# A change to a kernel

A Trainium2 kernel in raw Bass. Each change is traced through the code before it is run; then its result is given, and at the end why.

## The inputs

The reference program's inputs, by name, type and shape:

~~~text
L0_attn_input_embeddings: float32 [8, 256, 128]
L0_attn_token_ids: int32 [2, 256]
L0_attn_w_qkv: float32 [384, 128]
L0_attn_b_qkv: float32 [384]
L0_attn_w_out: float32 [128, 128]
L0_attn_b_out: float32 [128]
L0_ffn_fc1_A: float32 [32, 128, 64]
L0_ffn_fc1_B: float32 [32, 64, 512]
L0_ffn_fc2_A: float32 [32, 512, 64]
L0_ffn_fc2_B: float32 [32, 64, 128]
L0_ffn_fc1_logits: float32 [32]
L0_ffn_fc2_logits: float32 [32]
~~~

## The kernel

This version passes the check below.

~~~python
from contextlib import ExitStack
import concourse.bass as bass
from concourse import mybir
F32 = mybir.dt.float32
F32R = mybir.dt.float32r
BF16 = mybir.dt.bfloat16
ALU = mybir.AluOpType
ACT = mybir.ActivationFunctionType
AX = mybir.AxisListType
P = 128
B, S, D = 8, 256, 128
H, HD = 16, 8
WIN = 16
HALO = WIN // 2
QB = 32
KW = QB + WIN
NQ = 4
BLOCKS = S // QB
HALF = BLOCKS // 2
NWIN = BLOCKS + 1
XW = NWIN * QB
TILES = S // P
F = 512
FI = F // P
NP, R = 32, 64
CH = NP * R // P
CB = 2 * CH // B
MID = CH // CB
KK = P // R
GT = 4
GROUPS = B * TILES // GT
EPS = 1e-5
SCALE = float(HD) ** -0.5
def block_kernel(nc, x, xt, w_qk_t, w_v_t, b_qkv, w_out_t, b_out, narrow, wide, lg1, lg2, eye, band, qmask, out):
    x_v = x.rearrange("b (t p) d -> p (b t) d", p=P)
    out_v = out.rearrange("b (t p) d -> p (b t) d", p=P)
    narrow_v = narrow.rearrange("(c p) d -> p c d", p=P)
    wide_v = wide.rearrange("(c p) f -> p c f", p=P)
    with ExitStack() as ctx:
        def sb(name, shape, dt=F32):
            return ctx.enter_context(nc.sbuf_tensor(name, shape, dt))
        def sem(name):
            return ctx.enter_context(nc.semaphore(name))
        ident = sb("ident", [P, P])
        ident_bf = sb("ident_bf", [P, P], BF16)
        band_f = sb("band_f", [P, 3, KW])
        band_bf = sb("band_bf", [P, 3, NQ, KW], BF16)
        qm = sb("qm", [P, NQ])
        wqkT = sb("wqkT", [P, 2, D])
        wvT = sb("wvT", [P, NQ, NQ * HD])
        woutT = sb("woutT", [P, D])
        bqkv = sb("bqkv", [P, 3])
        bqm = sb("bqm", [P, NQ])
        bout = sb("bout", [P, D])
        row_bias = sb("row_bias", [P, D])
        xT = sb("xT", [P, XW])
        qx = sb("qx", [P, BLOCKS, NQ, QB])
        kx = sb("kx", [P, NQ, S + WIN])
        vx = sb("vx", [P, NWIN, NQ, NQ, HD + 1])
        top = sb("top", [P, 2, HALF * NQ])
        pr = sb("pr", [P, 2, HALF * NQ, 2 * QB])
        pT = sb("pT", [P, 2, HALF, NQ, 2, QB])
        rden = sb("rden", [P, BLOCKS * NQ])
        cx = sb("cx", [P, BLOCKS, NQ * HD])
        cT = sb("cT", [P, BLOCKS, QB])
        z = sb("z", [P, TILES, D])
        stats = sb("stats", [P, TILES, 6])
        mv = sb("mv", [P, TILES, 2])
        rstd = sb("rstd", [P, TILES])
        x1 = sb("x1", [P, TILES, D])
        xr = sb("xr", [P, B * TILES, D])
        x1_all = sb("x1_all", [P, B * TILES, D])
        x1h = sb("x1h", [P, B * S], F32R)
        x1l = sb("x1l", [P, B * S], F32R)
        lg = sb("lg", [P, 2, NP])
        lmax = sb("lmax", [P, 2])
        lsh = sb("lsh", [P, 2, NP])
        lexp = sb("lexp", [P, 2, NP])
        lsum = sb("lsum", [P, 2])
        linv = sb("linv", [P, 2])
        wcol = sb("wcol", [P, 2 * CH])
        nar = sb("nar", [P, 2 * CH, D])
        narw = sb("narw", [P, CB, D])
        wid = sb("wid", [P, 2 * CH, F])
        w1h = sb("w1h", [P, F], F32R)
        w1l = sb("w1l", [P, F], F32R)
        w2t = sb("w2t", [P, F])
        w2 = sb("w2", [P, FI, D])
        hT = sb("hT", [P, FI, GT * P])
        zz = sb("zz", [P, GT, D])
        stats2 = sb("stats2", [P, GT, 6])
        mv2 = sb("mv2", [P, GT, 2])
        rstd2 = sb("rstd2", [P, GT])
        yo = sb("yo", [P, GT, D])
        warm = sb("warm", [P, 1])
        epsc = sb("epsc", [P, GT])
        halfc = sb("halfc", [P, GT])
        ps = ctx.enter_context(nc.psum_tensor("ps", [P, 8, 512], F32))
        def scores_ps(u):
            return ps[:, 2 * u:2 * u + 2, 0:2 * NQ * KW]
        qk_ps = ps[:, 4, :]
        yt_ps = ps[:, 5, 0:S]
        v_ps = ps[:, 6, 0:NWIN * NQ * HD]
        C0 = NWIN * NQ * HD
        cx_ps = ps[:, 5:7, C0:C0 + HALF * NQ * (HD + 1)]
        w_ps = ps[:, 7, :]
        w2_ps = ps[:, 4, :]
        h_ps = [ps[:, 0, :], ps[:, 1, :], ps[:, 2, :], ps[:, 3, :]]
        ff_ps = ps[:, 6, :]
        fl_ps = [ps[:, 4 + t, 0:D] for t in range(GT)]
        x_loaded = sem("x_loaded")
        wqk_loaded = sem("wqk_loaded")
        wv_loaded = sem("wv_loaded")
        wout_loaded = sem("wout_loaded")
        resid_loaded = sem("resid_loaded")
        ident_loaded = sem("ident_loaded")
        band_loaded = sem("band_loaded")
        biases_loaded = sem("biases_loaded")
        logits_loaded = sem("logits_loaded")
        bout_loaded = sem("bout_loaded")
        parts_loaded = [sem(f"parts_loaded{n}") for n in range(2)]
        stored = sem("stored")
        xT_cleared = sem("xT_cleared")
        cleared = sem("cleared")
        vx_cleared = sem("vx_cleared")
        consts_made = sem("consts_made")
        warmed = sem("warmed")
        bqm_made = sem("bqm_made")
        rowb_ready = sem("rowb_ready")
        rowb_made = sem("rowb_made")
        lg_step = sem("lg_step")
        lg_exp = sem("lg_exp")
        wcol_made = sem("wcol_made")
        x_biased = sem("x_biased")
        qk_ready = sem("qk_ready")
        qk_placed = sem("qk_placed")
        v_ready = sem("v_ready")
        v_placed = sem("v_placed")
        scored = sem("scored")
        max_found = sem("max_found")
        shifted = sem("shifted")
        exp_done = sem("exp_done")
        p_turned = sem("p_turned")
        attended = sem("attended")
        den_inverted = sem("den_inverted")
        normalised = sem("normalised")
        cx_turned = sem("cx_turned")
        y_ready = sem("y_ready")
        z_added = sem("z_added")
        stats_made = sem("stats_made")
        mv_made = sem("mv_made")
        rstd_made = sem("rstd_made")
        x1_made = sem("x1_made")
        x1_kept = sem("x1_kept")
        x1_turned = sem("x1_turned")
        x1T_copied = sem("x1T_copied")
        x1T_split = sem("x1T_split")
        narrow_scaled = sem("narrow_scaled")
        composed = sem("composed")
        w1_copied = sem("w1_copied")
        w1_split = sem("w1_split")
        w2t_copied = sem("w2t_copied")
        w2_ready = sem("w2_ready")
        w2_copied = sem("w2_copied")
        h_ready = sem("h_ready")
        h_done = sem("h_done")
        ff_ready = sem("ff_ready")
        tile_ready = sem("tile_ready")
        zz_made = sem("zz_made")
        stats2_made = sem("stats2_made")
        mv2_made = sem("mv2_made")
        rstd2_made = sem("rstd2_made")
        yo_made = sem("yo_made")
        block = ctx.enter_context(nc.Block())
        def over_batches(eng, batch):
            batch(0, first=True)
            batch(1)
            with eng.Fori(2, MID) as b:
                batch(b)
            batch(MID, mid=True)
            with eng.Fori(MID + 1, B - 1) as b:
                batch(b)
            batch(B - 1, last=True)
        @block.sync
        def _(sp):
            sp.dma_start(wqkT[:, :, :], w_qk_t.rearrange("d (n m) -> d n m", n=2)).then_inc(wqk_loaded, 16)
            sp.wait_ge(xT_cleared, 1)
            sp.dma_start(xT[:, HALO:HALO + S], xt[:, 0, :]).then_inc(x_loaded, 16)
            sp.dma_start(wvT[:, :, :], w_v_t.rearrange("d (u e) -> d u e", u=NQ)).then_inc(wv_loaded, 16)
            sp.dma_start(band_f[:, :, :], band).then_inc(band_loaded, 16)
            sp.dma_start(woutT[:, :], w_out_t).then_inc(wout_loaded, 16)
            def load_parts(b):
                cs = bass.ds(b * CB, CB)
                if not (isinstance(b, int) and b == 0):
                    for n in range(2):
                        sp.wait_ge(parts_loaded[n], 16 * b)
                sp.dma_start(nar[:, cs, :], narrow_v[:, cs, :]).then_inc(parts_loaded[0], 16)
                sp.dma_start(wid[:, cs, :], wide_v[:, cs, :]).then_inc(parts_loaded[1], 16)
            load_parts(0)
            sp.dma_start(xr[:, :, :], x_v).then_inc(resid_loaded, 16)
            def batch(b, first=False, mid=False, last=False):
                if not last:
                    sp.wait_ge(v_ready, b + 1)
                    sp.dma_start(xT[:, HALO:HALO + S], xt[:, bass.ds(b + 1, 1), :].rearrange("d a s -> d (a s)"))\
                      .then_inc(x_loaded, 16)
                    load_parts(b + 1)
            over_batches(sp, batch)
            with sp.Fori(0, GROUPS - 1) as g:
                sp.wait_ge(yo_made, GT * (g + 1))
                sp.dma_start(out_v[:, bass.ds(g * GT, GT), :], yo[:, :, :]).then_inc(stored, 16)
            for t in range(0, GT, 2):
                sp.wait_ge(yo_made, GT * (GROUPS - 1) + t + 2)
                sp.dma_start(out_v[:, (GROUPS - 1) * GT + t:(GROUPS - 1) * GT + t + 2, :], yo[:, t:t + 2, :])\
                  .then_inc(stored, 16)
            sp.wait_ge(stored, 16 * (GROUPS + 1))
        @block.tensor
        def _(pe):
            def project(b):
                pe.wait_ge(x_loaded, 16 * (b + 1))
                for n in range(2):
                    mm = pe.matmul(qk_ps[:, n * S:(n + 1) * S], wqkT[:, n, :], xT[:, HALO:HALO + S],
                                   start=True, stop=True)
                mm.then_inc(qk_ready, 1)
            def values(b):
                if not (isinstance(b, int) and b == 0):
                    pe.wait_ge(v_placed, NQ * b)
                for m in range(NWIN):
                    for u in range(NQ):
                        mm = pe.matmul(v_ps[QB * u:QB * (u + 1), m * NQ * HD:(m + 1) * NQ * HD],
                                       xT[:, m * QB:(m + 1) * QB], wvT[:, u, :], start=True, stop=True)
                mm.then_inc(v_ready, 1)
            def scores(b):
                pe.wait_ge(qk_placed, 8 * (b + 1))
                for u in range(2):
                    for n in range(HALF):
                        m = u * HALF + n
                        o = scores_ps(u)[:, n // 2, (n % 2) * NQ * KW:(n % 2 + 1) * NQ * KW]
                        kind = 0 if m == 0 else 2 if m == BLOCKS - 1 else 1
                        pe.matmul(o, qx[:, m, :, :], kx[:, :, m * QB:m * QB + KW],
                                  start=True, stop=False)
                        mm = pe.matmul(o, ident_bf[:, :], band_bf[:, kind, :, :], start=False, stop=True)
                        if n % 2 == 1:
                            mm.then_inc(scored, 1)
            def attend(b):
                pe.wait_ge(v_placed, 4 * (b + 1))
                if not (isinstance(b, int) and b == 0):
                    pe.wait_ge(z_added, b)
                for u in range(2):
                    for n in range(HALF):
                        if n == 0:
                            pe.wait_ge(p_turned, 3 * b + u + 1)
                        if u == 1 and n == 2:
                            pe.wait_ge(p_turned, 3 * b + 3)
                        m = u * HALF + n
                        for j in range(NQ):
                            o = cx_ps[QB * j:QB * (j + 1), u, n * NQ * (HD + 1):(n + 1) * NQ * (HD + 1)]
                            for w in range(2):
                                mm = pe.matmul(o, pT[:, u, n, j, w, :], vx[:, m + w, j, :, :],
                                               start=(w == 0), stop=(w == 1))
                mm.then_inc(attended, 1)
            def project_out(b):
                if not (isinstance(b, int) and b == 0):
                    pe.wait_ge(x1T_split, b)
                pe.wait_ge(cx_turned, b + 1)
                for t in range(TILES):
                    mm = pe.matmul(yt_ps[:, t * D:(t + 1) * D], cT[:, t * HALF:(t + 1) * HALF, :],
                                   woutT[:, :], start=True, stop=True)
                mm.then_inc(y_ready, 1)
            def turn_x1(b):
                if not (isinstance(b, int) and b == B - 1):
                    pe.wait_ge(normalised, b + 2)
                pe.wait_ge(x1_made, 2 * b + 2)
                for t in range(TILES):
                    mm = pe.transpose(yt_ps[:, t * P:(t + 1) * P], x1[:, t, :], ident[:, :])
                mm.then_inc(x1_turned, 1)
            def compose(b, start=False, stop=False):
                pe.wait_ge(parts_loaded[1], 16 * (b + 1))
                pe.wait_ge(narrow_scaled, b + 1)
                for c in range(CB):
                    mm = pe.matmul(w_ps, narw[:, c, :],
                                   wid[:, bass.ds(b * CB + c, 1), :].rearrange("p a f -> p (a f)"),
                                   start=(start and c == 0), stop=(stop and c == CB - 1), skip_group_check=True)
                mm.then_inc(composed, 1)
            pe.wait_ge(wqk_loaded, 16)
            project(0)
            pe.wait_ge(wv_loaded, 16)
            values(0)
            pe.wait_ge(biases_loaded, 32)
            pe.wait_ge(wout_loaded, 16)
            pe.matmul(ps[:, 0, 0:D], bqkv[:, 2:3].broadcast_to([P, P]), woutT[:, :],
                      start=True, stop=True).then_inc(rowb_ready, 1)
            pe.wait_ge(ident_loaded, 16)
            pe.wait_ge(consts_made, 2)
            pe.wait_ge(cleared, 3)
            pe.wait_ge(rowb_made, 1)
            def batch(b, first=False, mid=False, last=False):
                scores(b)
                if not (isinstance(b, int) and b < 2):
                    turn_x1(b - 2)
                if not last:
                    project(b + 1)
                if mid:
                    pe.wait_ge(w1_split, 1)
                compose(b, start=(first or mid), stop=last)
                if not first:
                    project_out(b - 1)
                if not last:
                    values(b + 1)
                attend(b)
            over_batches(pe, batch)
            pe.wait_ge(w2t_copied, 1)
            for i in range(FI):
                mm = pe.transpose(w2_ps[:, i * D:(i + 1) * D], w2t[:, i * P:(i + 1) * P], ident[:, :])
            mm.then_inc(w2_ready, 1)
            def ff_in(g, i):
                f = slice(i * P, (i + 1) * P)
                tokens = bass.ds(g * GT * P, GT * P)
                pe.matmul(h_ps[i], w1h[:, f], x1h[:, tokens], start=True, stop=False)
                pe.matmul(h_ps[i], w1h[:, f], x1l[:, tokens], start=False, stop=False)
                pe.matmul(h_ps[i], w1l[:, f], x1h[:, tokens], start=False, stop=True).then_inc(h_ready, 1)
            def ff_out(g, i):
                pe.wait_ge(h_done, FI * g + i + 1)
                for t in range(GT):
                    mm = pe.matmul(ff_ps[:, t * D:(t + 1) * D], hT[:, i, t * P:(t + 1) * P], w2[:, i, :],
                                   start=(i == 0 and t == 0), stop=(i == FI - 1), skip_group_check=True)
                return mm
            def group(g):
                for i in range(FI):
                    ff_in(g, i)
                    if i == 1:
                        pe.wait_ge(zz_made, g)
                    if i >= 1:
                        ff_out(g, i - 1)
                ff_out(g, FI - 1).then_inc(ff_ready, 1)
            ff_in(0, 0)
            ff_in(0, 1)
            turn_x1(B - 2)
            ff_in(0, 2)
            project_out(B - 1)
            ff_in(0, 3)
            pe.wait_ge(w2_copied, 1)
            for i in range(FI):
                mm = ff_out(0, i)
            mm.then_inc(ff_ready, 1)
            turn_x1(B - 1)
            with pe.Fori(1, GROUPS - 1) as g:
                group(g)
            g = GROUPS - 1
            pe.wait_ge(x1T_split, B)
            pe.wait_ge(zz_made, g)
            def ff_tile(t, i):
                pe.wait_ge(h_done, FI * g + i + 1)
                return pe.matmul(fl_ps[t], hT[:, i, t * P:(t + 1) * P], w2[:, i, :],
                                 start=(i == 0), stop=(i == FI - 1))
            ff_in(g, 0)
            ff_in(g, 1)
            for i in range(2):
                ff_in(g, i + 2)
                for t in range(GT):
                    ff_tile(t, i)
            for t in range(GT):
                ff_tile(t, 2)
                ff_tile(t, 3).then_inc(tile_ready, 1)
        @block.scalar
        def _(act):
            act.dma_start(bqkv[:, :], b_qkv).then_inc(biases_loaded, 16)
            act.dma_start(qm[:, :], qmask).then_inc(biases_loaded, 16)
            act.wait_ge(xT_cleared, 1)
            act.activation(warm[:, :], xT[:, 0:1], ACT.Exp).then_inc(warmed, 1)
            act.dma_start(ident[:, :], eye).then_inc(ident_loaded, 16)
            act.dma_start(bout[:, :], b_out.rearrange("(a n) -> a n", a=1).broadcast_to([P, D]))\
               .then_inc(bout_loaded, 16)
            act.dma_start(lg[:, 0, :], lg1.rearrange("(a n) -> a n", a=1).broadcast_to([P, NP]))\
               .then_inc(logits_loaded, 16)
            act.dma_start(lg[:, 1, :], lg2.rearrange("(a n) -> a n", a=1).broadcast_to([P, NP]))\
               .then_inc(logits_loaded, 16)
            def place_qk(b):
                act.wait_ge(qk_ready, b + 1)
                for u in range(NQ):
                    act.activation(qx[:, :, u, :], qk_ps[:, 0:S].rearrange("p (m q) -> p m q", q=QB), ACT.Identity, bias=bqm[:, u:u + 1],
                                   scale=qm[:, u:u + 1]).then_inc(qk_placed, 1)
                for j in range(NQ):
                    r = slice(QB * j, QB * (j + 1))
                    act.activation(kx[r, j, HALO:HALO + S], qk_ps[r, S:2 * S], ACT.Identity,
                                   bias=bqkv[r, 1:2]).then_inc(qk_placed, 1)
            def place_v(b):
                act.wait_ge(v_ready, b + 1)
                for u in range(NQ):
                    r = slice(QB * u, QB * (u + 1))
                    act.activation(vx[r, :, :, u, 0:HD],
                                   v_ps[r, :].rearrange("p (m j d) -> p m j d", m=NWIN, j=NQ),
                                   ACT.Copy).then_inc(v_placed, 1)
            def exponentials(b, u):
                act.wait_ge(shifted, 2 * b + u + 1)
                act.activation(pr[:, u, :, 0:KW], pr[:, u, :, 0:KW], ACT.Exp).then_inc(exp_done, 1)
            def copy_x1T(b):
                act.wait_ge(x1_turned, b + 1)
                act.activation(x1h[:, bass.ds(b * S, S)], yt_ps, ACT.Copy).then_inc(x1T_copied, 1)
            act.wait_ge(cleared, 3)
            act.wait_ge(bqm_made, 1)
            place_qk(0)
            act.wait_ge(vx_cleared, 5)
            place_v(0)
            act.wait_ge(lg_step, 2)
            act.activation(lexp[:, :, :], lsh[:, :, :], ACT.Exp).then_inc(lg_exp, 1)
            def batch(b, first=False, mid=False, last=False):
                if mid:
                    act.wait_ge(composed, MID)
                    act.activation(w1h[:, :], w_ps, ACT.Copy).then_inc(w1_copied, 1)
                exponentials(b, 0)
                if not (isinstance(b, int) and b < 2):
                    copy_x1T(b - 2)
                exponentials(b, 1)
                if not last:
                    place_qk(b + 1)
                    act.wait_ge(normalised, b + 1)
                    place_v(b + 1)
            over_batches(act, batch)
            act.wait_ge(composed, B)
            act.activation(w2t[:, :], w_ps, ACT.Copy).then_inc(w2t_copied, 1)
            act.wait_ge(w2_ready, 1)
            act.activation(w2[:, :, :].rearrange("p i d -> p (i d)"), w2_ps, ACT.Copy).then_inc(w2_copied, 1)
            copy_x1T(B - 2)
            def gelu(g, first=False):
                for i in range(FI):
                    act.wait_ge(h_ready, FI * g + i + 1)
                    if i == 0 and not first:
                        act.wait_ge(ff_ready, g)
                    act.activation(hT[:, i, :], h_ps[i], ACT.Gelu_apprx_tanh).then_inc(h_done, 1)
            gelu(0, first=True)
            copy_x1T(B - 1)
            with act.Fori(1, GROUPS) as g:
                gelu(g)
        @block.vector
        def _(dve):
            dve.memset(xT[:, :], 0.0).then_inc(xT_cleared, 1)
            dve.memset(kx[:, :, :], 0.0).then_inc(cleared, 1)
            dve.memset(pr[:, 0, :, KW:], 0.0).then_inc(cleared, 1)
            dve.memset(pr[:, 1, :, KW:], 0.0).then_inc(cleared, 1)
            dve.wait_ge(vx_cleared, 1)
            for u in range(NQ):
                dve.memset(vx[QB * u:QB * (u + 1), :, :, u, HD], 1.0).then_inc(vx_cleared, 1)
            dve.wait_ge(biases_loaded, 32)
            dve.tensor_scalar(bqm[:, :], qm[:, :], bqkv[:, 0:1], None, ALU.mult).then_inc(bqm_made, 1)
            dve.wait_ge(band_loaded, 16)
            dve.tensor_copy(band_bf[:, :, :, :], band_f[:, :, :].unsqueeze(2).broadcast_to([P, 3, NQ, KW]))\
               .then_inc(consts_made, 1)
            dve.wait_ge(ident_loaded, 16)
            dve.tensor_copy(ident_bf[:, :], ident[:, :]).then_inc(consts_made, 1)
            dve.wait_ge(bout_loaded, 16)
            dve.wait_ge(rowb_ready, 1)
            dve.tensor_tensor(row_bias[:, :], ps[:, 0, 0:D], bout[:, :], ALU.add).then_inc(rowb_made, 1)
            def shift(b, u):
                s4 = scores_ps(u).rearrange("p c (g k) -> p c g k", k=KW)
                t3 = top[:, u, :].rearrange("p (c g) -> p c g", c=2)
                for c in range(2):
                    dve.wait_ge(scored, 4 * b + 2 * u + c + 1)
                    dve.tensor_reduce(t3[:, c, :], s4[:, c, :, :], AX.X, ALU.max).then_inc(max_found, 1)
                dve.wait_ge(max_found, 4 * b + 2 * u + 2)
                dve.tensor_tensor(pr[:, u, :, 0:KW].rearrange("p (c g) k -> p c g k", c=2), s4,
                                  t3.unsqueeze(3).broadcast_to([P, 2, HALF * NQ // 2, KW]),
                                  ALU.subtract).then_inc(shifted, 1)
            def add_residual(b):
                dve.wait_ge(y_ready, b + 1)
                dve.wait_ge(x_biased, b + 1)
                if not (isinstance(b, int) and b == 0):
                    dve.wait_ge(x1_made, 2 * b)
                dve.tensor_tensor(z[:, :, :], yt_ps.rearrange("p (t d) -> p t d", t=TILES),
                                  xr[:, bass.ds(b * TILES, TILES), :], ALU.add).then_inc(z_added, 1)
                dve.wait_ge(z_added, b + 1)
                for t in range(TILES):
                    dve.bn_stats(stats[:, t, :], z[:, t, :]).then_inc(stats_made, 1)
            def split_x1T(b):
                dve.wait_ge(x1T_copied, b + 1)
                s_ = bass.ds(b * S, S)
                dve.tensor_tensor(x1l[:, s_], yt_ps, x1h[:, s_], ALU.subtract).then_inc(x1T_split, 1)
            def moments(b):
                for t in range(TILES):
                    dve.bn_aggr(mv[:, t, :], stats[:, t, :]).then_inc(mv_made, 1)
            def turn_p(b, u, blocks=slice(0, HALF)):
                g = slice(blocks.start * NQ, blocks.stop * NQ)
                dve.wait_ge(exp_done, 2 * b + u + 1)
                dve.transpose(pT[:, u, blocks, :, :, :].rearrange("p n j w q -> p (n j w q)"),
                              pr[:, u, g, :].rearrange("p g k -> p (g k)")).then_inc(p_turned, 1)
            def normalise(b):
                c3 = cx_ps.rearrange("p a (g e) -> p a g e", e=HD + 1)
                dve.wait_ge(attended, b + 1)
                dve.reciprocal(rden[:, :].rearrange("p (a g) -> p a g", a=2), c3[:, :, :, HD]).then_inc(den_inverted, 1)
                dve.wait_ge(den_inverted, b + 1)
                dve.tensor_tensor(cx[:, :, :].rearrange("p (a m) (u d) -> p a (m u) d", a=2, u=NQ), c3[:, :, :, 0:HD],
                                  rden[:, :].rearrange("p (a g) -> p a g", a=2).unsqueeze(3)
                                  .broadcast_to([P, 2, HALF * NQ, HD]),
                                  ALU.mult).then_inc(normalised, 1)
                dve.wait_ge(normalised, b + 1)
                dve.transpose(cT[:, :, :].rearrange("p m q -> p (m q)"),
                              cx[:, :, :].rearrange("p m e -> p (m e)")).then_inc(cx_turned, 1)
            def batch(b, first=False, mid=False, last=False):
                shift(b, 0)
                if mid:
                    dve.wait_ge(w1_copied, 1)
                    dve.tensor_tensor(w1l[:, :], w_ps, w1h[:, :], ALU.subtract).then_inc(w1_split, 1)
                shift(b, 1)
                if not (isinstance(b, int) and b < 2):
                    split_x1T(b - 2)
                turn_p(b, 0)
                turn_p(b, 1, slice(0, HALF // 2))
                if not first:
                    add_residual(b - 1)
                    dve.wait_ge(stats_made, TILES * b)
                turn_p(b, 1, slice(HALF // 2, HALF))
                if not first:
                    moments(b - 1)
                normalise(b)
            dve.wait_ge(logits_loaded, 32)
            dve.tensor_reduce(lmax[:, :], lg[:, :, :], AX.X, ALU.max).then_inc(lg_step, 1)
            dve.wait_ge(lg_step, 1)
            dve.tensor_tensor(lsh[:, :, :], lg[:, :, :], lmax[:, :].unsqueeze(2).broadcast_to([P, 2, NP]),
                              ALU.subtract).then_inc(lg_step, 1)
            dve.wait_ge(lg_exp, 1)
            dve.tensor_reduce(lsum[:, :], lexp[:, :, :], AX.X, ALU.add).then_inc(lg_step, 1)
            dve.wait_ge(lg_step, 3)
            dve.reciprocal(linv[:, :], lsum[:, :]).then_inc(lg_step, 1)
            dve.wait_ge(lg_step, 4)
            for k in range(KK):
                r = slice(R * k, R * (k + 1))
                for n in range(2):
                    dve.tensor_scalar(wcol[r, n * CH:(n + 1) * CH], lexp[r, n, k::KK], linv[r, n:n + 1], None,
                                      ALU.mult).then_inc(wcol_made, 1)
            over_batches(dve, batch)
            split_x1T(B - 2)
            add_residual(B - 1)
            dve.wait_ge(stats_made, TILES * B)
            moments(B - 1)
            def finish(g, first=False):
                dve.wait_ge(ff_ready, g + 1)
                if first:
                    dve.wait_ge(x1_kept, B)
                else:
                    dve.wait_ge(yo_made, GT * g)
                dve.tensor_tensor(zz[:, :, :], ff_ps.rearrange("p (t d) -> p t d", t=GT),
                                  x1_all[:, bass.ds(g * GT, GT), :], ALU.add).then_inc(zz_made, 1)
                dve.wait_ge(zz_made, g + 1)
                for t in range(GT):
                    dve.bn_stats(stats2[:, t, :], zz[:, t, :]).then_inc(stats2_made, 1)
                dve.wait_ge(stats2_made, GT * (g + 1))
                for t in range(GT):
                    dve.bn_aggr(mv2[:, t, :], stats2[:, t, :]).then_inc(mv2_made, 1)
                if not first:
                    dve.wait_ge(stored, 16 * g)
                dve.wait_ge(rstd2_made, 2 * g + 2)
                for t in range(GT):
                    scale_tile(t)
            def scale_tile(t):
                dve.tensor_scalar(yo[:, t, :], zz[:, t, :], mv2[:, t, 0:1], rstd2[:, t:t + 1],
                                  ALU.subtract, ALU.mult).then_inc(yo_made, 1)
            def finish_tile(t):
                dve.wait_ge(rstd2_made, 2 * (GROUPS - 1 + t + 1))
                scale_tile(t)
            finish(0, first=True)
            split_x1T(B - 1)
            for g in range(1, GROUPS - 1):
                finish(g)
            g = GROUPS - 1
            dve.wait_ge(yo_made, GT * g)
            dve.wait_ge(stored, 16 * g)
            for t in range(GT):
                dve.wait_ge(tile_ready, t + 1)
                dve.tensor_tensor(zz[:, t, :], fl_ps[t], x1_all[:, g * GT + t, :], ALU.add).then_inc(zz_made, 1)
                dve.wait_ge(zz_made, g + t + 1)
                dve.bn_stats(stats2[:, t, :], zz[:, t, :]).then_inc(stats2_made, 1)
                dve.wait_ge(stats2_made, GT * g + t + 1)
                dve.bn_aggr(mv2[:, t, :], stats2[:, t, :]).then_inc(mv2_made, 1)
                if t > 0:
                    finish_tile(t - 1)
            finish_tile(GT - 1)
        @block.gpsimd
        def _(pool):
            pool.memset(vx[:, :, :, :, :], 0.0).then_inc(vx_cleared, 1)
            pool.memset(epsc[:, :], EPS).then_inc(rstd_made, 1)
            pool.memset(halfc[:, :], -0.5).then_inc(rstd_made, 1)
            pool.wait_ge(rowb_made, 1)
            pool.wait_ge(resid_loaded, 16)
            def bias_x(b):
                xb = xr[:, bass.ds(b * TILES, TILES), :]
                pool.tensor_tensor(xb, xb,
                                   row_bias[:, :].unsqueeze(1).broadcast_to([P, TILES, D]),
                                   ALU.add).then_inc(x_biased, 1)
            def scale_parts(b):
                pool.wait_ge(parts_loaded[0], 16 * (b + 1))
                if not (isinstance(b, int) and b == 0):
                    pool.wait_ge(composed, b)
                cs = bass.ds(b * CB, CB)
                pool.tensor_tensor(narw[:, :, :], nar[:, cs, :],
                                   wcol[:, cs].unsqueeze(2).broadcast_to([P, CB, D]),
                                   ALU.mult).then_inc(narrow_scaled, 1)
            def normalise_z(b, first=False):
                pool.wait_ge(mv_made, TILES * (b + 1))
                pool.tensor_tensor(rstd[:, :], mv[:, :, 1], epsc[:, 0:TILES], ALU.add).then_inc(rstd_made, 1)
                pool.wait_ge(rstd_made, 2 * b + 3)
                pool.tensor_tensor(rstd[:, :], rstd[:, :], halfc[:, 0:TILES], ALU.pow).then_inc(rstd_made, 1)
                pool.wait_ge(rstd_made, 2 * b + 4)
                if not first:
                    pool.wait_ge(x1_turned, b)
                    pool.wait_ge(x1_kept, b)
                pool.tensor_tensor(x1[:, :, :], z[:, :, :], mv[:, :, 0:1].broadcast_to([P, TILES, D]),
                                   ALU.subtract).then_inc(x1_made, 1)
                pool.wait_ge(x1_made, 2 * b + 1)
                pool.tensor_tensor(x1[:, :, :], x1[:, :, :], rstd[:, :].unsqueeze(2).broadcast_to([P, TILES, D]),
                                   ALU.mult).then_inc(x1_made, 1)
                pool.wait_ge(x1_made, 2 * b + 2)
                pool.tensor_copy(x1_all[:, bass.ds(b * TILES, TILES), :], x1[:, :, :]).then_inc(x1_kept, 1)
            bias_x(0)
            bias_x(1)
            pool.wait_ge(wcol_made, 4)
            scale_parts(0)
            scale_parts(1)
            normalise_z(0, first=True)
            with pool.Fori(1, B - 1) as b:
                bias_x(b + 1)
                scale_parts(b + 1)
                normalise_z(b)
            normalise_z(B - 1)
            with pool.Fori(0, GROUPS - 1) as g:
                pool.wait_ge(mv2_made, GT * (g + 1))
                pool.tensor_tensor(rstd2[:, :], mv2[:, :, 1], epsc[:, :], ALU.add).then_inc(rstd2_made, 1)
                pool.wait_ge(rstd2_made, 2 * g + 1)
                pool.tensor_tensor(rstd2[:, :], rstd2[:, :], halfc[:, :], ALU.pow).then_inc(rstd2_made, 1)
            g = GROUPS - 1
            pool.wait_ge(yo_made, GT * g)
            for t in range(GT):
                c = slice(t, t + 1)
                pool.wait_ge(mv2_made, GT * g + t + 1)
                pool.tensor_tensor(rstd2[:, c], mv2[:, t, 1:2], epsc[:, c], ALU.add).then_inc(rstd2_made, 1)
                pool.wait_ge(rstd2_made, 2 * (g + t) + 1)
                pool.tensor_tensor(rstd2[:, c], rstd2[:, c], halfc[:, c], ALU.pow).then_inc(rstd2_made, 1)
def shape_constants():
    import numpy as np
    eye = np.eye(P, dtype=np.float32)
    r = np.arange(P)[:, None] % QB
    w = np.arange(KW)[None, :]
    band = np.stack([(w >= r) & (w <= r + WIN) & (w >= HALO),
                     (w >= r) & (w <= r + WIN),
                     (w >= r) & (w <= r + WIN) & (w < KW - HALO)], axis=1)
    band = np.where(band, 0.0, -1e30).astype(np.float32)
    qmask = ((np.arange(P)[:, None] // HD) % NQ == np.arange(NQ)[None, :]) * SCALE
    return eye, band, qmask.astype(np.float32)
def kernel(**inputs):
    import numpy as np
    import concourse.bacc as bacc
    from concourse.bass_utils import run_bass_kernel_spmd
    eye, band, qmask = shape_constants()
    x = np.asarray(inputs["L0_attn_input_embeddings"])
    w_qkv = np.asarray(inputs["L0_attn_w_qkv"])
    rows = {
        "x": x,
        "x_t": x.transpose(2, 0, 1),
        "w_qk_t": w_qkv[:2 * D].T,
        "w_v_t": w_qkv[2 * D:].T.reshape(D, NQ, NQ, HD).transpose(0, 2, 1, 3).reshape(D, D),
        "b_qkv": np.asarray(inputs["L0_attn_b_qkv"]).reshape(3, D).T,
        "w_out_t": np.asarray(inputs["L0_attn_w_out"]).T,
        "b_out": np.asarray(inputs["L0_attn_b_out"]),
        "narrow": np.concatenate([np.asarray(inputs["L0_ffn_fc1_A"]).transpose(0, 2, 1).reshape(NP * R, D),
                                  np.asarray(inputs["L0_ffn_fc2_B"]).reshape(NP * R, D)]),
        "wide": np.concatenate([np.asarray(inputs["L0_ffn_fc1_B"]).reshape(NP * R, F),
                                np.asarray(inputs["L0_ffn_fc2_A"]).transpose(0, 2, 1).reshape(NP * R, F)]),
        "fc1_logits": np.asarray(inputs["L0_ffn_fc1_logits"]),
        "fc2_logits": np.asarray(inputs["L0_ffn_fc2_logits"]),
    }
    arrays = {"in_" + n: np.ascontiguousarray(a) for n, a in rows.items()}
    arrays.update(c_eye=eye, c_band=band, c_qmask=qmask)
    nc = bacc.Bacc("TRN2", target_bir_lowering=False, num_devices=1)
    args = [nc.dram_tensor(n, a.shape, F32, kind="ExternalInput").ap() for n, a in arrays.items()]
    out = nc.dram_tensor("out", (B, S, D), F32, kind="ExternalOutput").ap()
    block_kernel(nc, *args, out)
    r = run_bass_kernel_spmd(nc, [arrays], core_ids=[0])
    return r.results[0]["out"]
~~~

## The check

Each version is built for the chip and then run in the instruction-level simulator with its race detector on. The run must end, and the outputs must be finite and agree with the reference within bounds. A version can fail by a data race, a semaphore race, a deadlock, NaN or inf, wrong values, a read of memory that it has not written, or a refusal by the build. The simulator fills memory that was never written with NaN and refuses most reads of bytes that still belong to an earlier tile.

## Change 1, to the kernel above

~~~diff
--- before.py
+++ after.py
@@ -91,14 +91,16 @@
         stats2 = sb("stats2", [P, GT, 6])
         mv2 = sb("mv2", [P, GT, 2])
         rstd2 = sb("rstd2", [P, GT])
-        yo = sb("yo", [P, GT, D])
+        yo = sb("yo", [P, 2, GT, D])
         warm = sb("warm", [P, 1])
         epsc = sb("epsc", [P, GT])
         halfc = sb("halfc", [P, GT])
         ps = ctx.enter_context(nc.psum_tensor("ps", [P, 8, 512], F32))
         def scores_ps(u):
             return ps[:, 2 * u:2 * u + 2, 0:2 * NQ * KW]
-        qk_ps = ps[:, 4, :]
+        q_ps = ps[:, 4, 0:S]
+        def k_ps(first):
+            return ps[:, 7, 0:S] if first else ps[:, 4, S:2 * S]
         yt_ps = ps[:, 5, 0:S]
         v_ps = ps[:, 6, 0:NWIN * NQ * HD]
         C0 = NWIN * NQ * HD
@@ -184,7 +186,6 @@
         @block.sync
         def _(sp):
             sp.dma_start(wqkT[:, :, :], w_qk_t.rearrange("d (n m) -> d n m", n=2)).then_inc(wqk_loaded, 16)
-            sp.wait_ge(xT_cleared, 1)
             sp.dma_start(xT[:, HALO:HALO + S], xt[:, 0, :]).then_inc(x_loaded, 16)
             sp.dma_start(wvT[:, :, :], w_v_t.rearrange("d (u e) -> d u e", u=NQ)).then_inc(wv_loaded, 16)
             sp.dma_start(band_f[:, :, :], band).then_inc(band_loaded, 16)
@@ -207,20 +208,20 @@
             over_batches(sp, batch)
             with sp.Fori(0, GROUPS - 1) as g:
                 sp.wait_ge(yo_made, GT * (g + 1))
-                sp.dma_start(out_v[:, bass.ds(g * GT, GT), :], yo[:, :, :]).then_inc(stored, 16)
+                sp.dma_start(out_v[:, bass.ds(g * GT, GT), :],
+                             yo[:, bass.ds(g % 2, 1), :, :].rearrange("p a t d -> p (a t) d")).then_inc(stored, 16)
+            g = GROUPS - 1
             for t in range(0, GT, 2):
-                sp.wait_ge(yo_made, GT * (GROUPS - 1) + t + 2)
-                sp.dma_start(out_v[:, (GROUPS - 1) * GT + t:(GROUPS - 1) * GT + t + 2, :], yo[:, t:t + 2, :])\
-                  .then_inc(stored, 16)
+                sp.wait_ge(yo_made, GT * g + t + 2)
+                sp.dma_start(out_v[:, g * GT + t:g * GT + t + 2, :], yo[:, g % 2, t:t + 2, :]).then_inc(stored, 16)
             sp.wait_ge(stored, 16 * (GROUPS + 1))
         @block.tensor
         def _(pe):
             def project(b):
                 pe.wait_ge(x_loaded, 16 * (b + 1))
-                for n in range(2):
-                    mm = pe.matmul(qk_ps[:, n * S:(n + 1) * S], wqkT[:, n, :], xT[:, HALO:HALO + S],
-                                   start=True, stop=True)
-                mm.then_inc(qk_ready, 1)
+                first = isinstance(b, int) and b == 0
+                pe.matmul(k_ps(first), wqkT[:, 1, :], xT[:, HALO:HALO + S], start=True, stop=True).then_inc(qk_ready, 1)
+                pe.matmul(q_ps, wqkT[:, 0, :], xT[:, HALO:HALO + S], start=True, stop=True).then_inc(qk_ready, 1)
             def values(b):
                 if not (isinstance(b, int) and b == 0):
                     pe.wait_ge(v_placed, NQ * b)
@@ -245,6 +246,8 @@
                 pe.wait_ge(v_placed, 4 * (b + 1))
                 if not (isinstance(b, int) and b == 0):
                     pe.wait_ge(z_added, b)
+                else:
+                    pe.wait_ge(rowb_made, 1)
                 for u in range(2):
                     for n in range(HALF):
                         if n == 0:
@@ -281,18 +284,24 @@
                                    wid[:, bass.ds(b * CB + c, 1), :].rearrange("p a f -> p (a f)"),
                                    start=(start and c == 0), stop=(stop and c == CB - 1), skip_group_check=True)
                 mm.then_inc(composed, 1)
+            def ff_in(g, i):
+                f = slice(i * P, (i + 1) * P)
+                tokens = bass.ds(g * GT * P, GT * P)
+                pe.matmul(h_ps[i], w1h[:, f], x1h[:, tokens], start=True, stop=False)
+                pe.matmul(h_ps[i], w1h[:, f], x1l[:, tokens], start=False, stop=False)
+                pe.matmul(h_ps[i], w1l[:, f], x1h[:, tokens], start=False, stop=True).then_inc(h_ready, 1)
             pe.wait_ge(wqk_loaded, 16)
             project(0)
             pe.wait_ge(wv_loaded, 16)
+            pe.wait_ge(xT_cleared, 2)
             values(0)
             pe.wait_ge(biases_loaded, 32)
             pe.wait_ge(wout_loaded, 16)
-            pe.matmul(ps[:, 0, 0:D], bqkv[:, 2:3].broadcast_to([P, P]), woutT[:, :],
+            pe.matmul(yt_ps[:, 0:D], bqkv[:, 2:3].broadcast_to([P, P]), woutT[:, :],
                       start=True, stop=True).then_inc(rowb_ready, 1)
             pe.wait_ge(ident_loaded, 16)
             pe.wait_ge(consts_made, 2)
             pe.wait_ge(cleared, 3)
-            pe.wait_ge(rowb_made, 1)
             def batch(b, first=False, mid=False, last=False):
                 scores(b)
                 if not (isinstance(b, int) and b < 2):
@@ -306,18 +315,16 @@
                     project_out(b - 1)
                 if not last:
                     values(b + 1)
+                if last:
+                    pe.wait_ge(shifted, 2 * b + 1)
+                    ff_in(0, 0)
+                    ff_in(0, 1)
                 attend(b)
             over_batches(pe, batch)
             pe.wait_ge(w2t_copied, 1)
             for i in range(FI):
                 mm = pe.transpose(w2_ps[:, i * D:(i + 1) * D], w2t[:, i * P:(i + 1) * P], ident[:, :])
             mm.then_inc(w2_ready, 1)
-            def ff_in(g, i):
-                f = slice(i * P, (i + 1) * P)
-                tokens = bass.ds(g * GT * P, GT * P)
-                pe.matmul(h_ps[i], w1h[:, f], x1h[:, tokens], start=True, stop=False)
-                pe.matmul(h_ps[i], w1h[:, f], x1l[:, tokens], start=False, stop=False)
-                pe.matmul(h_ps[i], w1l[:, f], x1h[:, tokens], start=False, stop=True).then_inc(h_ready, 1)
             def ff_out(g, i):
                 pe.wait_ge(h_done, FI * g + i + 1)
                 for t in range(GT):
@@ -325,19 +332,18 @@
                                    start=(i == 0 and t == 0), stop=(i == FI - 1), skip_group_check=True)
                 return mm
             def group(g):
-                for i in range(FI):
-                    ff_in(g, i)
-                    if i == 1:
-                        pe.wait_ge(zz_made, g)
-                    if i >= 1:
-                        ff_out(g, i - 1)
-                ff_out(g, FI - 1).then_inc(ff_ready, 1)
-            ff_in(0, 0)
-            ff_in(0, 1)
+                ff_in(g, 0)
+                ff_in(g, 1)
+                pe.wait_ge(zz_made, g)
+                for i in range(2):
+                    ff_in(g, i + 2)
+                    ff_out(g, i)
+                ff_out(g, 2)
+                ff_out(g, 3).then_inc(ff_ready, 1)
+            ff_in(0, 2)
             turn_x1(B - 2)
-            ff_in(0, 2)
+            ff_in(0, 3)
             project_out(B - 1)
-            ff_in(0, 3)
             pe.wait_ge(w2_copied, 1)
             for i in range(FI):
                 mm = ff_out(0, i)
@@ -347,7 +353,6 @@
                 group(g)
             g = GROUPS - 1
             pe.wait_ge(x1T_split, B)
-            pe.wait_ge(zz_made, g)
             def ff_tile(t, i):
                 pe.wait_ge(h_done, FI * g + i + 1)
                 return pe.matmul(fl_ps[t], hT[:, i, t * P:(t + 1) * P], w2[:, i, :],
@@ -356,6 +361,8 @@
             ff_in(g, 1)
             for i in range(2):
                 ff_in(g, i + 2)
+                if i == 0:
+                    pe.wait_ge(zz_made, g)
                 for t in range(GT):
                     ff_tile(t, i)
             for t in range(GT):
@@ -375,13 +382,16 @@
             act.dma_start(lg[:, 1, :], lg2.rearrange("(a n) -> a n", a=1).broadcast_to([P, NP]))\
                .then_inc(logits_loaded, 16)
             def place_qk(b):
-                act.wait_ge(qk_ready, b + 1)
+                act.wait_ge(qk_ready, 2 * (b + 1))
                 for u in range(NQ):
-                    act.activation(qx[:, :, u, :], qk_ps[:, 0:S].rearrange("p (m q) -> p m q", q=QB), ACT.Identity, bias=bqm[:, u:u + 1],
+                    act.activation(qx[:, :, u, :], q_ps.rearrange("p (m q) -> p m q", q=QB), ACT.Identity,
+                                   bias=bqm[:, u:u + 1],
                                    scale=qm[:, u:u + 1]).then_inc(qk_placed, 1)
+                if isinstance(b, int) and b == 0:
+                    return
                 for j in range(NQ):
                     r = slice(QB * j, QB * (j + 1))
-                    act.activation(kx[r, j, HALO:HALO + S], qk_ps[r, S:2 * S], ACT.Identity,
+                    act.activation(kx[r, j, HALO:HALO + S], k_ps(False)[r, :], ACT.Identity,
                                    bias=bqkv[r, 1:2]).then_inc(qk_placed, 1)
             def place_v(b):
                 act.wait_ge(v_ready, b + 1)
@@ -418,22 +428,25 @@
             over_batches(act, batch)
             act.wait_ge(composed, B)
             act.activation(w2t[:, :], w_ps, ACT.Copy).then_inc(w2t_copied, 1)
+            def gelu(g, i):
+                act.wait_ge(h_ready, FI * g + i + 1)
+                act.activation(hT[:, i, :], h_ps[i], ACT.Gelu_apprx_tanh).then_inc(h_done, 1)
+            gelu(0, 0)
+            gelu(0, 1)
             act.wait_ge(w2_ready, 1)
             act.activation(w2[:, :, :].rearrange("p i d -> p (i d)"), w2_ps, ACT.Copy).then_inc(w2_copied, 1)
+            gelu(0, 2)
             copy_x1T(B - 2)
-            def gelu(g, first=False):
-                for i in range(FI):
-                    act.wait_ge(h_ready, FI * g + i + 1)
-                    if i == 0 and not first:
-                        act.wait_ge(ff_ready, g)
-                    act.activation(hT[:, i, :], h_ps[i], ACT.Gelu_apprx_tanh).then_inc(h_done, 1)
-            gelu(0, first=True)
+            gelu(0, 3)
             copy_x1T(B - 1)
             with act.Fori(1, GROUPS) as g:
-                gelu(g)
+                act.wait_ge(ff_ready, g)
+                for i in range(FI):
+                    gelu(g, i)
         @block.vector
         def _(dve):
-            dve.memset(xT[:, :], 0.0).then_inc(xT_cleared, 1)
+            dve.memset(xT[:, 0:HALO], 0.0).then_inc(xT_cleared, 1)
+            dve.memset(xT[:, HALO + S:], 0.0).then_inc(xT_cleared, 1)
             dve.memset(kx[:, :, :], 0.0).then_inc(cleared, 1)
             dve.memset(pr[:, 0, :, KW:], 0.0).then_inc(cleared, 1)
             dve.memset(pr[:, 1, :, KW:], 0.0).then_inc(cleared, 1)
@@ -442,14 +455,16 @@
                 dve.memset(vx[QB * u:QB * (u + 1), :, :, u, HD], 1.0).then_inc(vx_cleared, 1)
             dve.wait_ge(biases_loaded, 32)
             dve.tensor_scalar(bqm[:, :], qm[:, :], bqkv[:, 0:1], None, ALU.mult).then_inc(bqm_made, 1)
-            dve.wait_ge(band_loaded, 16)
-            dve.tensor_copy(band_bf[:, :, :, :], band_f[:, :, :].unsqueeze(2).broadcast_to([P, 3, NQ, KW]))\
-               .then_inc(consts_made, 1)
-            dve.wait_ge(ident_loaded, 16)
-            dve.tensor_copy(ident_bf[:, :], ident[:, :]).then_inc(consts_made, 1)
+            dve.wait_ge(qk_ready, 1)
+            for j in range(NQ):
+                r = slice(QB * j, QB * (j + 1))
+                if j == 0:
+                    dve.wait_ge(cleared, 1)
+                dve.tensor_scalar(kx[r, j, HALO:HALO + S], k_ps(True)[r, :], bqkv[r, 1:2], None,
+                                  ALU.add).then_inc(qk_placed, 1)
             dve.wait_ge(bout_loaded, 16)
             dve.wait_ge(rowb_ready, 1)
-            dve.tensor_tensor(row_bias[:, :], ps[:, 0, 0:D], bout[:, :], ALU.add).then_inc(rowb_made, 1)
+            dve.tensor_tensor(row_bias[:, :], yt_ps[:, 0:D], bout[:, :], ALU.add).then_inc(rowb_made, 1)
             def shift(b, u):
                 s4 = scores_ps(u).rearrange("p c (g k) -> p c g k", k=KW)
                 t3 = top[:, u, :].rearrange("p (c g) -> p c g", c=2)
@@ -545,41 +560,48 @@
                 dve.wait_ge(stats2_made, GT * (g + 1))
                 for t in range(GT):
                     dve.bn_aggr(mv2[:, t, :], stats2[:, t, :]).then_inc(mv2_made, 1)
-                if not first:
-                    dve.wait_ge(stored, 16 * g)
+                if g >= 2:
+                    dve.wait_ge(stored, 16 * (g - 1))
                 dve.wait_ge(rstd2_made, 2 * g + 2)
                 for t in range(GT):
-                    scale_tile(t)
-            def scale_tile(t):
-                dve.tensor_scalar(yo[:, t, :], zz[:, t, :], mv2[:, t, 0:1], rstd2[:, t:t + 1],
+                    scale_tile(g, t)
+            def scale_tile(g, t):
+                dve.tensor_scalar(yo[:, g % 2, t, :], zz[:, t, :], mv2[:, t, 0:1], rstd2[:, t:t + 1],
                                   ALU.subtract, ALU.mult).then_inc(yo_made, 1)
-            def finish_tile(t):
-                dve.wait_ge(rstd2_made, 2 * (GROUPS - 1 + t + 1))
-                scale_tile(t)
             finish(0, first=True)
             split_x1T(B - 1)
             for g in range(1, GROUPS - 1):
                 finish(g)
             g = GROUPS - 1
             dve.wait_ge(yo_made, GT * g)
-            dve.wait_ge(stored, 16 * g)
-            for t in range(GT):
-                dve.wait_ge(tile_ready, t + 1)
-                dve.tensor_tensor(zz[:, t, :], fl_ps[t], x1_all[:, g * GT + t, :], ALU.add).then_inc(zz_made, 1)
-                dve.wait_ge(zz_made, g + t + 1)
-                dve.bn_stats(stats2[:, t, :], zz[:, t, :]).then_inc(stats2_made, 1)
-                dve.wait_ge(stats2_made, GT * g + t + 1)
-                dve.bn_aggr(mv2[:, t, :], stats2[:, t, :]).then_inc(mv2_made, 1)
-                if t > 0:
-                    finish_tile(t - 1)
-            finish_tile(GT - 1)
+            dve.wait_ge(stored, 16 * (g - 1))
+            for n in range(GT + 3):
+                t = n
+                if t < GT:
+                    dve.wait_ge(tile_ready, t + 1)
+                    dve.tensor_tensor(zz[:, t, :], fl_ps[t], x1_all[:, g * GT + t, :], ALU.add).then_inc(zz_made, 1)
+                t = n - 1
+                if 0 <= t < GT:
+                    dve.wait_ge(zz_made, g + t + 1)
+                    dve.bn_stats(stats2[:, t, :], zz[:, t, :]).then_inc(stats2_made, 1)
+                t = n - 2
+                if 0 <= t < GT:
+                    dve.wait_ge(stats2_made, GT * g + t + 1)
+                    dve.bn_aggr(mv2[:, t, :], stats2[:, t, :]).then_inc(mv2_made, 1)
+                t = n - 3
+                if 0 <= t < GT:
+                    dve.wait_ge(rstd2_made, 2 * (g + t + 1))
+                    scale_tile(g, t)
         @block.gpsimd
         def _(pool):
             pool.memset(vx[:, :, :, :, :], 0.0).then_inc(vx_cleared, 1)
             pool.memset(epsc[:, :], EPS).then_inc(rstd_made, 1)
             pool.memset(halfc[:, :], -0.5).then_inc(rstd_made, 1)
-            pool.wait_ge(rowb_made, 1)
-            pool.wait_ge(resid_loaded, 16)
+            pool.wait_ge(band_loaded, 16)
+            pool.tensor_copy(band_bf[:, :, :, :], band_f[:, :, :].unsqueeze(2).broadcast_to([P, 3, NQ, KW]))\
+                .then_inc(consts_made, 1)
+            pool.wait_ge(ident_loaded, 16)
+            pool.tensor_copy(ident_bf[:, :], ident[:, :]).then_inc(consts_made, 1)
             def bias_x(b):
                 xb = xr[:, bass.ds(b * TILES, TILES), :]
                 pool.tensor_tensor(xb, xb,
@@ -609,10 +631,12 @@
                                    ALU.mult).then_inc(x1_made, 1)
                 pool.wait_ge(x1_made, 2 * b + 2)
                 pool.tensor_copy(x1_all[:, bass.ds(b * TILES, TILES), :], x1[:, :, :]).then_inc(x1_kept, 1)
+            pool.wait_ge(wcol_made, 4)
+            scale_parts(0)
+            pool.wait_ge(rowb_made, 1)
+            pool.wait_ge(resid_loaded, 16)
             bias_x(0)
             bias_x(1)
-            pool.wait_ge(wcol_made, 4)
-            scale_parts(0)
             scale_parts(1)
             normalise_z(0, first=True)
             with pool.Fori(1, B - 1) as b:
~~~

### Trace

1. The diff, hunk by hunk.
 - `yo` becomes `[P, 2, GT, D]`.
 - `qk_ps` splits into `q_ps` (bank 4, columns 0:256) and `k_ps(first)` (bank 7 for batch 0, else bank 4 columns 256:512).
 - Sync: the `xT_cleared` wait goes; stores read `yo` slot `g % 2`.
 - Tensor: `project` increments `qk_ready` twice; `values(0)` waits `xT_cleared` 2; the bias row moves from bank 0 to bank 5; the `rowb_made` wait moves into `attend(0)`; `ff_in(0,0)` and `ff_in(0,1)` move into the last batch; `group`, the first group's order and the last group's `zz_made` wait are rearranged.
 - Scalar: `place_qk(0)` leaves K alone; `gelu` is per chunk and interleaved.
 - Vector: two edge memsets of `xT`; K of batch 0; `finish` waits `stored` later; the last group is pipelined.
 - Pool: makes `band_bf` and `ident_bf`; `scale_parts(0)` comes before `bias_x`.

2. May the first load of `xT` run beside the memsets? The DMA writes columns 8:264; `xT[:, 0:HALO]` and `xT[:, HALO + S:]` write 0:8 and 264:288. The bytes are disjoint. Scalar reads only column 0 after count 1, which the first memset brings. `values(0)`, which reads all 288 columns, has `pe.wait_ge(xT_cleared, 2)`.

3. K of batch 0. PE issues K into bank 7 (`qk_ready` 1), then Q into bank 4 (2). The Trainium skill's tensor engine page states that matmuls complete in program order, so Vector's wait for 1 names the K matmul. Vector reads bank 7 while PE writes bank 4, so there is no collision.
 The four `tensor_scalar` writes start at partitions 0, 32, 64, 96, with one PSUM input and a `[32,1]` scalar from `bqkv`, loaded by `biases_loaded` 32. They follow the `kx` memset by `cleared` 1.
 Does `compose(0)` overwrite bank 7 too early? It follows `scores(0)`, which waits `qk_placed` 8: four from Scalar, four from Vector. Scalar's next increments need `qk_ready` 4, from `project(1)`, issued after that wait. Hence 8 has one possible set of increments. For b = 1, 16 is all earlier ones plus eight from Scalar; b = 7 gives 64 alike.

4. The bias row in bank 5. PE writes `yt_ps[:, 0:D]`; Vector reads it at `rowb_made`. The next writer of bank 5 is `attend(0)` with u = 0, which has `pe.wait_ge(rowb_made, 1)`. Scores now start without that wait, but banks 0 to 3 no longer hold the row.

5. Can the start deadlock? PE before `scores(0)` needs `consts_made` 2 (Pool, from two loads) and `cleared` 3. Pool then waits `wcol_made` 4, which needs `lg_exp` from Scalar after `place_v(0)`, which needs `v_ready` 1, before any Pool dependence of PE. `compose(0)` needs `narrow_scaled` 1, next on Pool. `bias_x` has its `rowb_made` and `resid_loaded` waits before it. No cycle appears. The two Pool copies have SBUF operands; their cast to bf16 is elementwise.

6. The early `ff_in`. In batch 7 PE waits `shifted` 15, which is `shift(7,0)`, the last read of banks 0 and 1. Tokens 0:512 come from batches 0 and 1; `project_out(6)` just waited `x1T_split` 6. `w1_split` was waited at MID. Banks 2 and 3 are written after `attend(7)`, whose `p_turned` waits stand behind both shifts.

7. Tail order. Scalar: w2t copy, gelu 0, gelu 1, w2 copy (`w2_ready`), gelu 2, `copy_x1T(6)`, gelu 3, `copy_x1T(7)`. PE: w2 transposes, `ff_in(0,2)`, `turn_x1(6)`, `ff_in(0,3)`, `project_out(7)` at `x1T_split` 7, then the outputs. Each Scalar wait is served by earlier PE work, and `project_out(7)` needs only `copy_x1T(6)`. No cycle. GROUPS is 4, so the PE loop runs g = 1, 2. Before `ff_in(g,0)` PE has waited `h_done` 4g, so bank 0 is read out; `zz_made` g precedes the first `ff_out` into bank 6. In the last group `ff_in` uses banks 0 to 2 before `zz_made` 3, and `ff_tile` to banks 4 to 7 comes after it. `act.wait_ge(ff_ready, g)` protects `hT`.

8. The last group on Vector. Before `zz` is rewritten `yo_made` 12 is met. For t = 0 the chain is `zz_made` 4, `stats2_made` 13, Pool's `mv2_made` 13, `rstd2_made` 8; for t = 3 it is 7, 16, 16, 14. These counts match the increments (3, 12, 12 and 6 beforehand).

9. The stores. Does the wait before a `yo` slot is reused name one store? Sync runs g = 0, 1, 2: `sp.wait_ge(yo_made, GT * (g + 1))` and then a DMA adding 16 to the single `stored`. Between stores Sync does not wait on `stored`.
 - g = 0: Vector fills slot 0, `yo_made` 4, store 0 starts.
 - g = 1: `if g >= 2` is false, so Vector fills slot 1 with no wait on `stored`; `yo_made` 8; store 1 starts. Nothing requires store 0 to be complete.
 - g = 2: Vector does `dve.wait_ge(stored, 16 * (g - 1))`, that is 16, then overwrites slot 0, which store 0 reads.
 
 Stores 0 and 1 may both be in flight at that wait. The skill's DMA page says that a DMA's 16 counts come from engines that finish independently, and that with two DMAs in flight on one semaphore a threshold can be met partly by the later one's counts; one issuing queue gives no completion order either. So 16 may be, say, 12 from store 0 and 4 from store 1.

10. Does another chain close it? PE, Scalar and Pool never wait on `stored`; Sync waits on it only at the end, for 80. Group 1's work takes time, but time is not an order. The version before waited `stored` 16 in `finish(1)`, before `yo_made` 8, so store 1 could not start until store 0 had ended. That wait is gone. At g = 3, the wait for 32 can likewise mix stores 1 and 2, as store 2's issue follows only the doubtful 16.

11. Remaining places. `yo` grows by 2 KiB per partition, against a large total from `wid` (64 KiB) and about 100 KiB besides, under 208 KiB. The runtime `g % 2` in `bass.ds` depends on expression lowering; the printed lines do not show it refused.

12. Weighing. Everything in steps 2 to 8 closes. The open fault is the wait for `stored` 16, which increments of store 0 and store 1 can both meet because nothing orders store 1 after store 0. The overwrite of slot 0 under store 0 is its consequence, a data race behind the same wait. The order is missing on every schedule, so a detector should report the semaphore first. The forecast is a semaphore race on `stored`.

Verdict before the run: it fails with a semaphore race (chance of passing: 9 in 100).

### Result

The version failed with a semaphore race.

~~~text
SemaphoreRace: DVE (I-1949) waits for semaphore $112 stored >= 16, which can be met by SP (I-188) (incremented it to 16) and also by SP (I-188) (incremented it to 32): on hardware the wait may pass after either.
~~~

## Trying a fix

Steps 9 and 10 found this: DVE's `stored >= 16` is the g = 2 wait in `finish`, and SP's looped store brings the count to 16, then to 32, unordered. Sync must finish each looped store before starting the next; this also covers the wait for 32.

~~~diff
--- before.py
+++ after.py
@@ -211,4 +211,5 @@
                 sp.dma_start(out_v[:, bass.ds(g * GT, GT), :],
                              yo[:, bass.ds(g % 2, 1), :, :].rearrange("p a t d -> p (a t) d")).then_inc(stored, 16)
+                sp.wait_ge(stored, 16 * (g + 1))
             g = GROUPS - 1
             for t in range(0, GT, 2):
~~~

Store 1 now starts only after `stored` 16, so its increments follow those that Vector's wait counts; store 2 follows 32 likewise. The last two stores follow Vector's own wait through `yo_made`. Vector still fills slot 1 without waiting on `stored`. Sync's new wait needs only its own store, so no cycle arises, and no space is added. A fault hidden elsewhere in the wide change is the main risk. Chance of passing: 88 in 100.

The patched version passed the check.

The run confirms that the race on `stored` is gone and no other fault shows; the patched version was not run on a chip. The patch cures the fault but over-orders: looped stores no longer overlap, and the last stores also await store 2. Waiting for `16 * g` before the looped DMA would spare the last stores that wait, though the looped stores would still run one after another. "Sync must finish" is too strong: Vector's old wait for `16 * g` in every group but the first also orders the stores, and one semaphore per slot of `yo` would let two of them overlap safely. Restoring group 1's wait alone would leave stores 1 and 2 unordered, and with them the wait for 32. Vector fills slot 1 without waiting only at g = 1.

## Why change 1 failed

The deciding rule is the one that step 9 takes from the Trainium skill's DMA page: two DMAs in flight on one semaphore can fill each other's threshold. In the passing kernel `dve.wait_ge(stored, 16 * g)` stood before the `yo` write of every group but the first, so store g could not start before store g - 1 had ended. A chip would be harmed too by that page's rule: slot 0 may be overwritten while store 0 still reads it (not run).

The trace in hindsight. The forecast before change 1's run was right. Step 9 decided it, by running groups 0, 1 and 2 by hand, and step 10 correctly named the wait lost at group 1.

Step 11 is false in one sum: "about 100 KiB besides" recounts to about 113 KiB, some 177 KiB with `wid`, still under 208 KiB. Its doubt about the runtime `g % 2` in `bass.ds` is settled: the version built and reached the race, and the patched version keeps that expression and passes. Step 10 was also right to doubt the wait for 32 at g = 3; the patched version orders store 2's end before the last stores and store 1's end before store 2. The overwrite of slot 0 was not reported separately.

To carry over. When a store buffer is doubled and the wait before reuse is relaxed by one trip, check whether two stores on one semaphore can now be in flight when that wait, which counts only the earlier one, is evaluated.
